# A change to a kernel

A Trainium2 kernel in raw Bass. Each change is traced through the code before it is run; then its result is given, and at the end why.

## The inputs

From the reference program:

~~~python
kernel_name = 'mk_gnn_preln_d2_gnn_r8_e1ab3c'
~~~

The reference program's inputs, by name, type and shape:

~~~text
x: float32 [12500, 32]
src: int32 [200000]
dst: int32 [200000]
edge_attr_16: float32 [200000, 16]
L0_gnn_Wf1: float32 [80, 64]
L0_gnn_bf1: float32 [64]
L0_gnn_Wf2: float32 [64, 64]
L0_gnn_bf2: float32 [64]
L0_gnn_Wn1: float32 [64, 64]
L0_gnn_bn1: float32 [64]
L0_gnn_Wn2: float32 [64, 32]
L0_gnn_bn2: float32 [32]
~~~

## The kernel

This version passes the check below. Parts that the changes do not touch are left out, as marked.

~~~python
from contextlib import ExitStack
import concourse.bass as bass
from concourse import mybir
P = 128
F32 = mybir.dt.float32
BF16 = mybir.dt.bfloat16
I32 = mybir.dt.int32
U32 = mybir.dt.uint32
ALU = mybir.AluOpType
ACT = mybir.ActivationFunctionType
AX = mybir.AxisListType.X
N, D, E, EA, HID = 12500, 32, 200000, 16, 64
NB = -(-N // P)
U = 4
R = 4
NBP = -(-(NB + 1) // (2 * U)) * 2 * U
NG = NBP // U
W = U * R
NI = -(-(-(-E // P) + NB) // W)
J = NI * W
EP = (-(-E // P) + W) * P
NP, NC = 125, E // 125
# ... lines 23 to 26 left out
JC = J // 4
DA, DB, HC = 13, 8, 800
EA_PARTS = 8
H3 = 3 * D
SW = 4
TW = -(-(-(-E // P)) // W)
# ... lines 33 to 39 stand in the diff
        self.eng, self.sem, self.n, self.base, self.tick = eng, sem, 0, 0, tick
    def link(self, ins):
        self.n += 1
        ins.then_inc(self.sem, 1)
        return self.n
    def wait(self, mark=None):
        self.eng.wait_ge(self.sem, self.base + (self.n if mark is None else mark))
        if self.tick is not None:
            self.eng.sem_inc(self.tick, 1)
    def step(self, ins):
        self.link(ins)
        self.wait()
def bcast(ap, n):
# ... lines 53 to 59 stand in the diff
        def sem(name):
            return ctx.enter_context(nc.semaphore(name))
        def sems(name, n):
            return [sem(f"{name}{i}") for i in range(n)]
        def dram(name, shape, dt=F32):
            return nc.dram_tensor(name, shape, dt).ap()
        by_d_sd = dram("by_d_sd", [EP, 2], I32)
# ... lines 67 to 73 stand in the diff
        iota_h = sb("iota_h", [P, P], BF16)
        iota_blk1 = sb("iota_blk1", [P, NB])
        ones = sb("ones", [P, P])
        ident = sb("ident", [P, P])
        before = sb("before", [P, P])
# ... lines 79 to 81 left out
        ident_h = sb("ident_h", [P, P], BF16)
        thr_row = sb("thr_row", [P, NB + 1])
# ... lines 84 to 89 left out
        hsum = sb("hsum", [DA * 8, DB])
# ... lines 91 to 98 stand in the diff
        wn1 = sb("wn1", [HID, HID])
        bn1c = sb("bn1c", [2 * HID, 1])
        wn2 = sb("wn2", [2 * HID, 2, D])
        bn2r = sb("bn2r", [1, D])
        xs = sb("xs", [P, NBP, D])
# ... lines 104 to 114 stand in the diff
        srec = [rest[:, w * W * REC:(w + 1) * W * REC].rearrange("p (t c) -> p t c", c=REC) for w in range(SW)]
        at_ = SW * W * REC
        accs = rest[:, at_:at_ + 2 * U * ACC].rearrange("p (k u c) -> p k u c", k=2, u=U)
# ... lines 118 to 127 left out
        wide = sb("wide", [P, 2, J])
        wide_flat = wide[:, :, :].rearrange("p k j -> p (k j)")
        A_, B_ = DA * HC // 2, DB * HC // 2
# ... lines 131 to 137 stand in the diff
        blk_i = tmp_flat[0:NP, 0:NC].bitcast(I32)
        digits = tmp_flat[0:NP, NC:2 * NC].bitcast(BF16).rearrange("p (k c) -> p k c", k=2)
        nblk = tmp_flat[0:NP, NC:NC + NC // 2].bitcast(BF16)
        later = tmp_flat[0:NP, NC + NC // 2:2 * NC].bitcast(BF16)
# ... lines 142 to 145 left out
        lt = sb("lt", [NP, NB + 1])
        first_i = sb("first_i", [NP, 1], I32)
        first_f = sb("first_f", [NP, 1])
# ... lines 149 to 169 left out
        blk = [sched[32 * k:32 * k + 1, :] for k in (2, 3)]
# ... lines 171 to 177 left out
        ohd_h = sb("ohd_h", [P, 2, U, P], BF16)
# ... lines 179 to 182 left out
        oht = sb("oht", [P, 2, U, P])
# ... lines 184 to 192 stand in the diff
        s_oh = [ohd[:, 0, :, :], ohd[:, 1, :, :], oht[:, 0, :, :], oht[:, 1, :, :]]
        src_row = sb("src_row", [P, SW, W])
        didx = sb("didx", [P, SW, W, 2], I32)
        h2g = ring_flat[:, LN_:LN_ + RING * W * D].rearrange("p (t f) -> p t f", f=D)
# ... lines 197 to 213 left out
        pb = [ctx.enter_context(nc.psum_tensor(f"bank{i}", [P, 512], F32)) for i in range(8)]
        x_in, w_in, nat_in = sem("x_in"), sem("w_in"), sem("nat_in")
        by_d_copied, ea_first, tail_written = sem("by_d_copied"), sem("ea_first"), sem("tail_written")
        tails_set = sem("tails_set")
        consts = sem("consts")
# ... lines 219 to 226 stand in the diff
        ld_nat, gs_ready = sems("ld_nat", 8), sem("gs_ready")
        hd_ps, cmb_ready, ohd32_ready = sem("hd_ps"), sem("cmb_ready"), sem("ohd32_ready")
        b1_ready = sem("b1_ready")
        hot_ready, hist_ps, hexp_ready, ncol_ps, ncol_ready = sem("hot_ready"), sem("hist_ps"), sem("hexp_ready"), sem("ncol_ps"), sem("ncol_ready")
        first_in, lt_ready, row_ps, row_ready, rows_in = sem("first_in"), sem("lt_ready"), sem("row_ps"), sem("row_ready"), sem("rows_in")
        start_ready = sem("start_ready")
        n_ready, tiles_ready, tend_ready = sem("n_ready"), sem("tiles_ready"), sem("tend_ready")
        ge_ready, sched_ps, sched_read, sched_done = sem("ge_ready"), sem("sched_ps"), sem("sched_read"), sem("sched_done")
        viol_ready, viol_in, flag_ready = sem("viol_ready"), sem("viol_in"), sem("flag_ready")
        fb_ld, fb_sc = sem("fb_ld"), sems("fb_sc", EA // 2 + 1)
        ld_sd, ld_ea, gat, sct = sems("ld_sd", R), sems("ld_ea", R), sems("gat", R), sems("sct", R)
# ... lines 238 to 240 left out
        pool_tick, act_tick, pe_tick, dve_tick = sem("pool_tick"), sem("act_tick"), sem("pe_tick"), sem("dve_tick")
# ... lines 242 to 253 left out
        gathered = sem("gathered")
# ... lines 255 to 274 left out
        def rounds_of(eng, n, body):
            body(0, True, False)
            with eng.Fori(1, n - 1) as i:
                body(i, False, False)
            body(n - 1, False, True)
        def span(eng, a, b, body):
            if b - a == 1:
                body(a, False, False)
            else:
                with eng.Fori(a, b) as i:
                    body(i, False, False)
        def ea_part(c):
            n = EP // EA_PARTS
            return tuple(t[:, c * n:(c + 1) * n].rearrange("f (a e) -> f a e", e=n // 16) for t in (by_d_ea, ea))
        @block.sync
# ... lines 290 to 313 stand in the diff
                        sp.wait_ge(relu_ready, i * R + r + 1 - R)
                    for u in range(U):
# ... lines 316 to 324 stand in the diff
            sp.dma_start(records[E:EP - W * P, :], tail_rec[0:EP - W * P - E, :]).then_inc(tail_written, 16)
            sp.dma_start(records[EP - W * P:EP, :].rearrange("(t p) f -> p t f", p=P), bcast_mid(tail_rec[:, :], W)).then_inc(tail_written, 16)
            with sp.Fori(1, NTW // 8) as s:
# ... lines 328 to 334 stand in the diff
            sp.wait_ge(tail_written, 32)
            def load_records(i, first, last):
                for w in range(SW):
                    at = nc.values_load_multi_w_load_instructions(
                        window[0:1, bass.ds(i * SW + w, 1)], engines=[sp.engine], min_val=0, max_val=EP - W * P,
                        skip_runtime_bounds_check_because="the schedule clamps it to this range")[1][0]
                    if not first:
                        sp.wait_ge(ssum_ready, (i * SW + w + 1) * R - SW * R)
                    sp.dma_start(srec[w], records[bass.ds(at, W * P), :].rearrange("(t p) c -> p t c", p=P)).then_inc(ld_srec[w], 16)
            rounds_of(sp, NI // SW, load_records)
            sp.wait_ge(h2_ready, 1)
            sp.dma_start(h2_rows.rearrange("(b p) f -> p b f", p=P), h[:, :, :]).then_inc(h2_written, 16)
            def load_dst(i, first, windows=SW):
                for w in range(windows):
                    if not first:
                        sp.wait_ge(gh[w], 16 * W * i)
# ... lines 351 to 356 left out
            sp.wait_ge(all_added, 1)
            sp.dma_start(out[0:N_FULL * P, :].rearrange("(b p) f -> p b f", p=P), xs[:, 0:N_FULL, :]).then_inc(y_out, 16)
# ... lines 359 to 366 stand in the diff
            ea_cols = ea[:, 0:E].rearrange("f (p c) -> p f c", p=NP)
            last_at = pool.to_reg(EA * EP - 1)
# ... lines 369 to 376 left out
            own.wait()
# ... lines 378 to 451 left out
        def _(pool):
# ... lines 453 to 476 left out
            pool.wait_ge(by_d_copied, 16)
            pool.wait_ge(flag_ready, 1)
            unsorted_edges = pool.value_load(flag[0:1, 0:1], min_val=0, max_val=1 << 20)
            with pool.If(unsorted_edges > 0):
                pool.wait_ge(ea_first, 16)
# ... lines 482 to 487 left out
            with nc.allow_non_contiguous_dma(reason="one index of each row"):
                pool.dma_start(first_i[:, :], by_d_sd[0:E, :].rearrange("(p c) k -> p c k", p=NP)[:, 0, 1:2]).then_inc(first_in, 16)
            pool.wait_ge(row_ready, 1)
# ... lines 491 to 511 stand in the diff
                pool.sem_inc(pool_tick, 1)
                pool.wait_ge(relu_ready, i * R + r + 1)
                pool.sem_inc(pool_tick, 1)
                for u in range(U):
                    nc.gpsimd.indirect_dma_start(
                        out=records, out_offset=bass.IndirectOffsetOnAxis(ap=pos[:, r, u:u + 1].bitcast(U32), axis=0),
                        in_=rec[:, r, u, :], in_offset=None, bounds_check=end, oob_is_err=False).then_inc(sct[r], 16)
# ... lines 519 to 533 stand in the diff
            def src_one_hots(i, first, last):
                for w in range(SW):
                    pool.wait_ge(src_rows_ready, i * SW + w + 1)
                    pool.sem_inc(pool_tick, 1)
                    nc.gpsimd.tensor_copy(src_row[:, w, :], pairs[:, bass.ds((i * SW + w) * W, W), 0]).then_inc(src_row_copied, 1)
# ... lines 539 to 575 left out
        def _(act):
            def copy_attributes(c):
                to, of = ea_part(c)
                act.dma_start(to, of).then_inc(ea_first if c == 0 else ea_copied, 16)
            act.dma_start(xs[:, 0:NB, :], x.rearrange("p (b f) -> p b f", f=D)).then_inc(x_in, 16)
            act.dma_start(by_d_sd.rearrange("(p c) f -> p (c f)", p=EP // P), sd.rearrange("(p c) f -> p (c f)", p=EP // P)).then_inc(by_d_copied, 16)
# ... lines 582 to 586 left out
            nc.scalar.activation(wf2T[:, :], pb[6][0:HID, 0:ACC], ACT.Copy).then_inc(wf2T_ready, 1)
# ... lines 588 to 593 left out
                copy_attributes(c)
# ... lines 595 to 639 stand in the diff
            def hidden(i, r, first):
                v = i * R + r + 1
                act.wait_ge(pre_ready, v)
                pre = pb[2][:, :].rearrange("p (u c) -> p u c", u=U)
                if not (first and r == 0):
                    act.wait_ge(sum_ready, v - 1)
                nc.scalar.activation(rf[:, :, 0:HID], pre[:, :, 0:HID], ACT.Relu)
                if not first:
                    act.wait_ge(sct[r], 16 * U * i)
                    act.sem_inc(act_tick, 1)
                nc.scalar.copy(rec[:, r, :, HID + 1:REC].bitcast(I32), rec_i[:, r, :, :])
                nc.scalar.activation(rec[:, r, :, 0:HID], pre[:, :, HID:P], ACT.Relu).then_inc(relu_ready, 1)
            def edges(i, first, last):
                for r in range(R):
                    hidden(i, r, first)
                    if r < R - 1:
                        transposed(i, r + 1)
                        expanded(i, r + 1)
                    elif not last:
                        transposed(i + 1, 0)
                        expanded(i + 1, 0)
# ... lines 661 to 663 left out
            def record_indices(i, first, last):
                for w in range(SW):
                    act.wait_ge(ld_srec[w], 16 * (i + 1))
                    act.sem_inc(act_tick, 1)
                    for r in range(R):
                        j0 = (i * SW + w) * W + r * U
                        at = four(act, e0[0], j0, W - 1)
# ... lines 671 to 683 left out
            nc.scalar.activation(stat[:, 1, :], stat[:, 1, :], ACT.Sqrt).then_inc(std2_ready, 1)
        @block.tensor
        def _(pe):
            def histogram(m):
                pe.wait_ge(hot_ready, m + 1)
# ... lines 689 to 694 left out
            nc.tensor.transpose(pb[6][0:HID, 0:ACC], wf2e[:, :], ident[0:ACC, 0:ACC]).then_inc(wf2T_ps, 1)
# ... lines 696 to 716 stand in the diff
                nc.tensor.matmul(pb[7][0:NB, 482:483], upto[0:NB, 0:NB], tile_col[:, 3:4], start=True, stop=True).then_inc(tend_ready, 1)
            def schedule(k, c):
                n = 1 - k
                w = n * (J // JC) + c
                if c == 0:
# ... lines 722 to 767 stand in the diff
                pe.wait_ge(ohd_ready, v)
                pe.sem_inc(pe_tick, 1)
                for u in range(U):
                    ins = nc.tensor.transpose(oht_ps[:, u * P:(u + 1) * P], ohd_h[:, r % 2, u, :], ident_h[:, :])
                ins.then_inc(tp_ready, 1)
            def expand(i, r, very_first=False):
                v = i * R + r + 1
                at = four(pe, blk[1], i * W + r * U, NB)
                if not very_first:
                    pe.wait_ge(cmb_ready, v - 1)
                    pe.sem_inc(pe_tick, 1)
                pe.wait_ge(oht_ready, v)
                pe.sem_inc(pe_tick, 1)
                for u in range(U):
# ... lines 782 to 801 stand in the diff
                o = ohs[:, r % 2, :, :]
                if not (first and r == 0):
                    pe.wait_ge(q_read, v - 1)
                    pe.sem_inc(pe_tick, 1)
# ... lines 806 to 812 left out
            def sums(i, r, first):
                v = i * R + r + 1
                if not (first and r == 0):
                    pe.wait_ge(acc_done, v - 1)
                    pe.sem_inc(pe_tick, 1)
                pe.wait_ge(relu_ready, v)
                pe.sem_inc(pe_tick, 1)
                pe.wait_ge(ohd32_ready, v)
# ... lines 821 to 849 stand in the diff
                    for r in range(R):
                        v = (i * SW + w) * R + r + 1
                        pe.wait_ge(soh_ready, v)
                        pe.sem_inc(pe_tick, 1)
                        pe.wait_ge(phot_ready, v)
                        pe.sem_inc(pe_tick, 1)
# ... lines 856 to 859 left out
            pe.wait_ge(relu_ready, NI * R)
            pe.wait_ge(acc_done, NI * R)
            rounds_of(pe, NI // SW, sum_records)
            nc.tensor.matmul(pb[7][:, 0:D], ones[0:1, :], bn2r[:, :], start=True, stop=True).then_inc(b1_ready, 1)
# ... lines 864 to 901 left out
            def sum_neighbours(i, first, last):
                for w in range(SW):
                    at = window_of(pe, ring_slot, (i * SW + w) * W, RING * W - 1)
# ... lines 905 to 917 left out
        def _(dve):
# ... lines 919 to 930 left out
            def scale_relu(std_sem):
                dve.wait_ge(std_sem, 1)
                own.step(nc.vector.reciprocal(stat[:, 0, :], stat[:, 1, :]))
                own.step(nc.vector.tensor_tensor(h[:, :, :], h[:, :, :], bcast(stat[:, 0, :], D), ALU.mult))
                return nc.vector.tensor_scalar(h[:, :, :], h[:, :, :], 0.0, None, ALU.max)
# ... lines 936 to 954 left out
            mean_of(own, xs, slice(0, NBP))
            dve.wait_ge(viol_in, 16)
            own.step(nc.vector.reduce_sum(flag_f[:, :], viol_row[:, :], axis=AX))
# ... lines 958 to 971 stand in the diff
            def digit_one_hots(m):
                cols = slice(m * HC, (m + 1) * HC)
                for a in range(DA):
                    nc.vector.tensor_scalar(hot_a[m][:, :, a, :], digits[:, 0, cols].rearrange("p (g k) -> p g k", k=8), float(a), None, ALU.is_equal)
# ... lines 976 to 986 stand in the diff
            nc.vector.scalar_tensor_tensor(start_col[:, :], row_f[:, :], float(NC), in_row[:, :], op0=ALU.mult, op1=ALU.add).then_inc(start_ready, 1)
            dve.wait_ge(start_ready, 1)
            for n, k in enumerate((1, 0)):
# ... lines 990 to 993 left out
                else:
# ... lines 995 to 997 left out
                    nc.vector.tensor_tensor(hexp[:, :, :], pick[:, :, :], bcast_mid(hsum[:, :], DA), ALU.mult).then_inc(hexp_ready, 1)
# ... lines 999 to 1005 left out
                own.wait()
# ... lines 1007 to 1010 left out
                nc.vector.tensor_tensor(tile_col[:, 3:4], tile_col[:, 3:4], edge_col[:, 3:4], ALU.mult).then_inc(tiles_ready, 1)
# ... lines 1012 to 1017 left out
                nc.vector.tensor_scalar(ge[:, :], jrow[:, :], tend[:, k:k + 1], None, ALU.is_ge).then_inc(ge_ready, 1)
# ... lines 1019 to 1028 stand in the diff
                    own.step(nc.vector.tensor_scalar(e0[k][:, :], e0f[:, :], top, None, ALU.min))
                    nc.vector.tensor_scalar(gs_row, e0[k][:, :], 7, RG - 1, ALU.arith_shift_right, ALU.bitwise_and).then_inc(gs_ready, 1)
                    dve.sem_inc(sched_done, 1)
                else:
# ... lines 1033 to 1035 left out
                    own.link(nc.vector.tensor_copy(window[:, :], first_))
                    own.step(nc.vector.tensor_tensor(steps[:, :, 1:W], steps[:, :, 1:W], bcast(first_, W - 1), ALU.subtract))
# ... lines 1038 to 1045 stand in the diff
                return [small[:, r % 2, m, :] for m in range(7)]
            def dst_row(i, r):
# ... lines 1048 to 1051 left out
                chain.wait(floats)
                row = chain.link(nc.vector.tensor_tensor(dloc, sdf[:, r % 2, :, 1], base_row[1][:, bass.ds(i * W + r * U, U)], ALU.subtract))
                return row
            def dst_one_hot(r, row):
                dloc, clamp, valid, key, off, skey, _ = small_of(r)
                chain.wait(row)
# ... lines 1058 to 1071 left out
            def add_step(dst, at, src, width, u):
                to = dst[:, bass.ds(at[u], 1), :].rearrange("p a c -> p (a c)")
# ... lines 1074 to 1088 left out
            def add_and_prepare(i, r, first, ahead):
                v = i * R + r + 1
                at = four(dve, blk[1], i * W + r * U, NB)
# ... lines 1092 to 1104 left out
                chain.wait(added)
                add_step(acc, at, pb[3], ACC, 3).then_inc(acc_done, 1)
            assert U == 4
            per = R * (8 + 3 + 3)
            def edges(i, first, last):
                chain.n, chain.base = FRONT, i * per
                for r in range(R):
                    positions(i, r, first)
                    ahead = (i, r + 2) if r < R - 2 else None if last else (i + 1, r + 2 - R)
                    add_and_prepare(i, r, first, ahead)
                assert last or chain.n == FRONT + per, (chain.n, FRONT, per)
            for r in range(2):
# ... lines 1117 to 1123 stand in the diff
            dve.wait_ge(pre_ready, NI * R)
# ... lines 1125 to 1135 left out
            def records_summed(i, first, last):
                schain.n = 0
                added = None
                for w in range(SW):
                    at = window_of(dve, blk[0], (i * SW + w) * W, NB)
# ... lines 1141 to 1183 left out
            def nodes(i, first, last):
# ... lines 1185 to 1191 left out
                for k in range(2):
                    to = xs[:, bass.ds((i * 2 + k) * U, U), :]
# ... lines 1194 to 1200 left out
            def neighbour_one_hot(i, w, r, u):
                col = bass.ds((i * SW + w) * W + r * U + u, 1)
                ins = nc.vector.tensor_tensor(s_oh[r][:, u, :], iota128[:, :], pairs[:, col, 0].broadcast_to([P, P]), ALU.is_equal)
                if u == U - 1:
                    ins.then_inc(noh_ready, 1)
            def neighbours(i, first, last):
                gchain.n = 0
                added = None
                for w in range(SW):
                    at = window_of(dve, blk[0], (i * SW + w) * W, NB)
# ... lines 1211 to 1236 left out
            rounds_of(dve, NI // SW, neighbours)
            dve.sem_inc(all_added, 1)
N_W = 7
# ... lines 1240 to 1245 stand in the diff
    from concourse.bass_utils import run_bass_kernel_spmd
    nc = bacc.Bacc("TRN2", target_bir_lowering=False, num_devices=1)
    w = {name: np.asarray(inputs[f"L0_gnn_{name}"]) for name in ("Wf1", "bf1", "Wf2", "bf2", "Wn1", "bn1", "Wn2", "bn2")}
# ... lines 1249 to 1258 stand in the diff
        wn2[k * HID:(k + 1) * HID, k, :] = w["Wn2"]
    sd = np.zeros((EP, 2), inputs["src"].dtype)
    sd[0:E, 0], sd[0:E, 1], sd[E:EP, 1] = inputs["src"], inputs["dst"], FAR
    ea = np.zeros((EA, EP), np.float32)
# ... lines 1263 to 1269 stand in the diff
    for name, a in laid.items():
        a = np.ascontiguousarray(a)
# ... lines 1272 to 1277 left out
~~~

## The check

Each version is built for the chip and then run in the instruction-level simulator with its race detector on. The run must end, and the outputs must be finite and agree with the reference within bounds. A version can fail by a data race, a semaphore race, a deadlock, NaN or inf, wrong values, a read of memory that it has not written, or a refusal by the build. The simulator fills memory that was never written with NaN and refuses most reads of bytes that still belong to an earlier tile.

## Change 1, to the kernel above

~~~diff
--- before.py
+++ after.py
@@ -33,7 +33,7 @@
 RING = 16
 RG = 8 * W
 NTW = TW
-assert NI % 8 == 0 and NTW % 8 == 2 and RG >= NB - 1 + 3 * U
+assert NI % 8 == 0 and NTW % 8 == 2
 assert E % 125 == 0 and JC <= 512 and J % 4 == 0 and NI % SW == 0 and TW < NI - SW and EP >= TW * W * P and EP // P - W < TW * W
 class Chain:
     def __init__(self, eng, sem, tick=None):
@@ -53,7 +53,7 @@
     return ap.unsqueeze(2).broadcast_to([ap.shape[0], ap.shape[1], n])
 def bcast_mid(ap, n):
     return ap.unsqueeze(1).broadcast_to([ap.shape[0], n, ap.shape[1]])
-def build(nc, x, sd, ea, w12_in, w3_in, wf2e_in, wn1_in, bn1_in, wn2_in, bn2_in, out):
+def build(nc, x, sd, ea, wdst_in, wsrc_in, wf2e_in, wn1_in, bn1_in, wn2_in, bn2_in, out):
     with ExitStack() as ctx:
         def sb(name, shape, dt=F32):
             return ctx.enter_context(nc.sbuf_tensor(name, shape, dt))
@@ -67,7 +67,7 @@
         by_d_ea = dram("by_d_ea", [EA, EP])
         fb_rows = dram("fb_rows", [NP, NB])
         fb_cols = dram("fb_cols", [NP, NB])
-        t2_rows = dram("t2_rows", [NBP * P, P])
+        h3_rows = dram("h3_rows", [NBP * P, H3], BF16)
         records = dram("records", [EP, REC])
         h2_rows = dram("h2_rows", [NBP * P, D])
         iota128 = sb("iota128", [P, P])
@@ -91,8 +91,8 @@
         hexp = sb("hexp", [DA * 8, DA, DB])
         ncol = sb("ncol", [NB, 1])
         tail_rec = sb("tail_rec", [P, REC])
-        w12 = sb("w12", [P, U, P])
-        w3 = sb("w3", [H3 + 1 + EA, P])
+        wdst = sb("wdst", [H3, P])
+        wsrc = sb("wsrc", [H3 + 1 + EA, P])
         wf2e = sb("wf2e", [ACC, HID])
         wf2T = sb("wf2T", [HID, ACC])
         wflow = sb("wflow", [ACC, 2, 2 * HID])
@@ -104,11 +104,13 @@
         stat = sb("stat", [P, 2, NBP])
         h3 = sb("h3", [P, NBP, H3], BF16)
         ring_flat = sb("ring", [P, RG * P])[:, :]
-        ring = ring_flat.rearrange("p (t c) -> p t c", c=P)
+        hring = ring_flat[:, 0:RG * H3 // 2].bitcast(BF16).rearrange("p (t c) -> p t c", c=H3)
         LN_ = NBP * D
         h = ring_flat[:, 0:LN_].rearrange("p (b f) -> p b f", f=D)
         lnt = ring_flat[:, LN_:2 * LN_].rearrange("p (b f) -> p b f", f=D)
         rest = ring_flat[:, 2 * LN_:RG * P]
+        cmb_dst = rest[0:H3, 0:2 * U * P].rearrange("p (k u n) -> p k u n", k=2, u=U)
+        assert RG * H3 // 2 <= 2 * LN_
         acc = sb("acc", [P, NBP, ACC])
         acc_flat = acc[:, :, :].rearrange("p b c -> p (b c)")
         jrow = sb("jrow", [NB, J])[:, :]
@@ -131,7 +133,6 @@
         hot_a = [t[0:NP, :].bitcast(BF16).rearrange("p (g a k) -> p g a k", a=DA, k=8)
                  for t in (ring_flat[:, LN_:LN_ + A_], ring_flat[:, LN_ + A_:LN_ + 2 * A_])]
         hot_b = [t[0:NP, :].bitcast(BF16).rearrange("p (b c) -> p b c", b=DB) for t in (acc_flat[:, 0:B_], wide_flat[:, 0:B_])]
-        ln_tmp = acc_flat[:, B_:B_ + LN_].rearrange("p (b f) -> p b f", f=D)
         assert LN_ + 2 * A_ <= RG * P and B_ + LN_ <= NBP * ACC and B_ <= 2 * J and NC == 2 * HC and HC % 8 == 0
         base_row = [wide[:, k, :] for k in range(2)]
         tmp_flat = acc_flat[:, B_:B_ + LN_]
@@ -184,9 +185,6 @@
         oht_h = oht[:, 0, :, :].rearrange("p u n -> p (u n)").bitcast(BF16).rearrange("p (k u n) -> p k u n", k=2, u=U)
         cmb_all = sb("cmb", [P, R, U, P])
         cmb = cmb_all[0:H3 + 1 + EA, :, :, :]
-        t2s = cmb_all[:, 0:2, :, :]
-        before_b = ohd_h[:, :, :, :].rearrange("p k u n -> p (k u n)").bitcast(F32)
-        hs, hT = (before_b[:, m * 2 * P:(m + 1) * 2 * P].rearrange("p (k n) -> p k n", k=2) for m in range(2))
         rf = sb("rf", [P, U, ACC])
         junk_d = ohd[:, :, :, :].rearrange("p k u n -> p (k u n)")[:, 0:NC // 2].bitcast(BF16)
         ge = oht[:, :, :, :].rearrange("p k u n -> p (k u n)")[0:NB, 0:J // 2].bitcast(BF16)
@@ -219,8 +217,7 @@
         pool_own, dve_own = sem("pool_own"), sem("dve_own")
         rearranged = sem("rearranged")
         var_ready, std_ready, h_ready = sem("var_ready"), sem("std_ready"), sem("h_ready")
-        hs_ready, hsT_ready, hT_ready, tab_ready = sem("hs_ready"), sem("hsT_ready"), sem("hT_ready"), sem("tab_ready")
-        t2s_ready, t2_written = sem("t2s_ready"), sems("t2_written", 2)
+        h3_written, base_copied, srcT_ps = sem("h3_written"), sem("base_copied"), sem("srcT_ps")
         r1_ready, r2_ready, hi_ready, mid_ready, lo_ready = sem("r1_ready"), sem("r2_ready"), sem("hi_ready"), sem("mid_ready"), sem("lo_ready")
         ea_copied = sem("ea_copied")
         ones_set = sem("ones_set")
@@ -290,24 +287,14 @@
         def _(sp):
             sp.dma_start(nat[:, :, :], sd[0:E, :].rearrange("(p c) k -> p c k", p=NP)).then_inc(nat_in, 16)
             sp.dma_start(row_next[0:NP - 1, :], sd[0:E, :].rearrange("(p c) k -> p c k", p=NP)[1:NP, 0, :]).then_inc(nat_in, 16)
-            for to, of in ((w12[:, :, :].rearrange("p u c -> p (u c)"), w12_in), (w3[:, :], w3_in), (wf2e[:, :], wf2e_in), (wn1[:, :], wn1_in),
+            for to, of in ((wdst[:, :], wdst_in), (wsrc[:, :], wsrc_in), (wf2e[:, :], wf2e_in), (wn1[:, :], wn1_in),
                            (bn1c[:, :], bn1_in), (wn2[:, :, :].rearrange("p k f -> p (k f)"), wn2_in), (bn2r[:, :], bn2_in)):
                 sp.dma_start(to, of).then_inc(w_in, 16)
-            def store_t2(i, first, last):
-                for k in range(2):
-                    sp.wait_ge(t2s_ready, i * 2 + k + 1)
-                    sp.dma_start(t2_rows[bass.ds((i * 2 + k) * (U * P), U * P), :].rearrange("(u p) f -> p u f", p=P),
-                                 t2s[:, k, :, :]).then_inc(t2_written[k], 16)
-            rounds_of(sp, NG // 2, store_t2)
-            sp.wait_ge(sched_done, 1)
-            sp.wait_ge(rearranged, 1)
-            sp.wait_ge(by_d_copied, 16)
-            sp.wait_ge(ea_first, 16)
             def load_sources(i, m):
                 sp.dma_start(sidx[:, m, :, :], by_d_sd[bass.ds(i * (W * P), W * P), :].rearrange("(t p) k -> p t k", p=P)).then_inc(ld_nat[m], 16)
             def load_edges(i, m, first, sources):
                 if sources:
-                    load_sources(i + 1, (m + 1) % 8)
+                    load_sources(i + 2, (m + 2) % 8)
                 for r in range(R):
                     at = four(sp, e0[1], i * W + r * U, EP - W * P)
                     if not first:
@@ -316,9 +303,16 @@
                         sp.dma_start(rec_i[:, r, u, :], by_d_sd[bass.ds(at[u], P), :]).then_inc(ld_sd[r], 16)
                     for u in range(U):
                         sp.dma_start(cmb[H3 + 1:H3 + 1 + EA, r, u, :], by_d_ea[:, bass.ds(at[u], P)]).then_inc(ld_ea[r], 16)
+            sp.wait_ge(rearranged, 1)
+            sp.wait_ge(by_d_copied, 16)
             load_sources(0, 0)
-            for k in range(2):
-                sp.wait_ge(t2_written[k], 16 * (NG // 2))
+            load_sources(1, 1)
+            sp.wait_ge(hi_ready, 1)
+            sp.wait_ge(mid_ready, 1)
+            sp.wait_ge(lo_ready, 1)
+            sp.dma_start(h3_rows.rearrange("(b p) f -> p b f", p=P), h3[:, :, :]).then_inc(h3_written, 16)
+            sp.wait_ge(sched_done, 1)
+            sp.wait_ge(ea_first, 16)
             for m in range(8):
                 load_edges(m, m, m == 0, True)
             sp.wait_ge(ea_copied, 16 * (EA_PARTS - 1))
@@ -328,7 +322,7 @@
                 for m in range(8):
                     load_edges(s * 8 + m, m, False, True)
             for m in range(8):
-                load_edges(NTW // 8 * 8 + m, m, False, m < NTW % 8 - 1)
+                load_edges(NTW // 8 * 8 + m, m, False, m < NTW % 8 - 2)
             sp.wait_ge(sched_done, 2)
             for r in range(R):
                 sp.wait_ge(sct[r], 16 * U * NI)
@@ -359,8 +353,7 @@
             sp.dma_start(out[N_FULL * P:N, :], xs[0:N_TAIL, N_FULL, :]).then_inc(y_out, 16)
             sp.wait_ge(y_out, 32)
             sp.wait_ge(h2_written, 16)
-            for k in range(2):
-                sp.wait_ge(t2_written[k], 16 * (NG // 2))
+            sp.wait_ge(h3_written, 16)
         FB_STEPS = 15
         def rearrange_edges(pool):
             sd_cols = sd[0:E, :].rearrange("(p c) k -> p c k", p=NP)
@@ -491,21 +484,19 @@
             nc.gpsimd.indirect_dma_start(
                 out=rows, out_offset=None, in_=by_d_sd[0:E, :].rearrange("(p c) k -> p (c k)", p=NP),
                 in_offset=bass.IndirectOffsetOnAxis(ap=row_i[:, :].bitcast(U32), axis=0)).then_inc(rows_in, 16)
-            for k in range(2):
-                pool.wait_ge(t2_written[k], 16 * (NG // 2))
             pool.wait_ge(rearranged, 1)
             nc.gpsimd.memset(cmb[H3:H3 + 1, :, :, :], 1.0).then_inc(ones_set, 1)
-            pool.wait_ge(mid_ready, 1)
             pool.wait_ge(hist_ps, 2)
-            pool.wait_ge(sched_done, 2)
+            pool.wait_ge(h3_written, 16)
             end = pool.to_reg(E - 1)
-            def gather_t2(s, m, r):
+            assert RG >= NB - 1 + U * LEAD
+            def gather_h3(s, m, r):
                 if r == 0:
                     pool.wait_ge(ld_nat[m], 16 * (s + 1))
                     pool.sem_inc(pool_tick, 1)
                 for u in range(U):
                     nc.gpsimd.indirect_dma_start(
-                        out=ring[:, m * W + r * U + u, :], out_offset=None, in_=t2_rows,
+                        out=hring[:, m * W + r * U + u, :], out_offset=None, in_=h3_rows,
                         in_offset=bass.IndirectOffsetOnAxis(ap=sidx[:, m, r * U + u, 0:1].bitcast(U32), axis=0)).then_inc(gat[r], 16)
             def scatter_records(i, r):
                 pool.wait_ge(pos_ready, i * R + r + 1)
@@ -519,15 +510,15 @@
             def edges(s, gathers):
                 for m in range(8):
                     for r in range(R):
-                        m2, r2 = m + (r + 2) // R, (r + 2) % R
+                        m2, r2 = m + (r + LEAD) // R, (r + LEAD) % R
+                        scatter_records(s * 8 + m, r)
                         if m2 < gathers:
-                            gather_t2(s + m2 // 8, m2 % 8, r2)
-                        scatter_records(s * 8 + m, r)
-            gather_t2(0, 0, 0)
-            gather_t2(0, 0, 1)
-            edges(0, 9)
+                            gather_h3(s + m2 // 8, m2 % 8, r2)
+            for g in range(LEAD):
+                gather_h3(0, g // R, g % R)
+            edges(0, 10)
             with pool.Fori(1, NTW // 8) as s:
-                edges(s, 9)
+                edges(s, 10)
             edges(NTW // 8, NTW % 8)
             pool.wait_ge(pre_ready, NI * R)
             pool.wait_ge(sum_ready, NI * R)
@@ -595,45 +586,27 @@
             act.wait_ge(var_ready, 1)
             nc.scalar.activation(stat[:, 1, :], stat[:, 1, :], ACT.Sqrt).then_inc(std_ready, 1)
             act.wait_ge(h_ready, 1)
-            def stage_h(i, k, first):
-                if not first:
-                    act.wait_ge(hsT_ready, i * 2 + k - 1)
-                    act.sem_inc(act_tick, 1)
-                nc.scalar.activation(hs[:, k, :].rearrange("p (u f) -> p u f", u=U), h[:, bass.ds((i * 2 + k) * U, U), :], ACT.Copy).then_inc(hs_ready, 1)
-            def tables(i, first, last):
-                for k in range(2):
-                    act.wait_ge(hsT_ready, i * 2 + k + 1)
-                    nc.scalar.activation(hT[:, k, :], pb[k][:, 0:P], ACT.Copy).then_inc(hT_ready, 1)
-                if not last:
-                    for k in range(2):
-                        stage_h(i + 1, k, False)
-                for k in range(2):
-                    act.wait_ge(tab_ready, i * 2 + k + 1)
-                    act.sem_inc(act_tick, 1)
-                    if not first:
-                        act.wait_ge(t2_written[k], 16 * i)
-                        act.sem_inc(act_tick, 1)
-                    nc.scalar.activation(t2s[:, k, :, :].rearrange("p u c -> p (u c)"), pb[2 + k][:, :], ACT.Copy).then_inc(t2s_ready, 1)
-            for k in range(2):
-                stage_h(0, k, True)
-            tables(0, True, False)
             nc.scalar.activation(h3[:, :, 0:D], h, ACT.Copy).then_inc(hi_ready, 1)
-            span(act, 1, 8, tables)
             act.wait_ge(r1_ready, 1)
-            nc.scalar.activation(h3[:, :, D:2 * D], ln_tmp, ACT.Copy).then_inc(mid_ready, 1)
-            span(act, 8, NG // 2 - 1, tables)
-            tables(NG // 2 - 1, False, True)
+            nc.scalar.activation(h3[:, :, D:2 * D], h, ACT.Copy).then_inc(mid_ready, 1)
             act.wait_ge(r2_ready, 1)
-            nc.scalar.activation(h3[:, :, 2 * D:H3], ln_tmp, ACT.Copy).then_inc(lo_ready, 1)
+            nc.scalar.activation(h3[:, :, 2 * D:H3], h, ACT.Copy).then_inc(lo_ready, 1)
+            for n, k in enumerate((1, 0)):
+                for c in range(J // JC):
+                    act.wait_ge(sched_ps, n * (J // JC) + c + 1)
+                    nc.scalar.activation(base_row[k][:, c * JC:(c + 1) * JC], pb[6][:, 0:JC], ACT.Copy).then_inc(base_copied, 1)
             def transposed(i, r):
                 v = i * R + r + 1
                 act.wait_ge(tp_ready, v)
                 nc.scalar.activation(oht_h[:, r % 2, :, :].rearrange("p u n -> p (u n)"), oht_ps, ACT.Copy).then_inc(oht_ready, 1)
             def expanded(i, r):
                 v = i * R + r + 1
+                act.wait_ge(srcT_ps, v)
+                act.sem_inc(act_tick, 1)
+                nc.scalar.activation(cmb[0:H3, r, :, :].rearrange("p u n -> p (u n)"), pb[5][0:H3, :], ACT.Copy)
                 act.wait_ge(hd_ps, v)
                 act.sem_inc(act_tick, 1)
-                nc.scalar.activation(cmb[0:H3, r, :, :].rearrange("p u n -> p (u n)"), pb[1][0:H3, :], ACT.Copy).then_inc(cmb_ready, 1)
+                nc.scalar.activation(cmb_dst[:, r % 2, :, :].rearrange("p u n -> p (u n)"), pb[1][0:H3, :], ACT.Copy).then_inc(cmb_ready, 1)
                 act.wait_ge(ohd_ready, v)
                 act.sem_inc(act_tick, 1)
                 nc.scalar.activation(ohd[:, r % 2, :, :], ohd_h[:, r % 2, :, :], ACT.Copy).then_inc(ohd32_ready, 1)
@@ -696,21 +669,6 @@
             pe.wait_ge(wf2T_ready, 1)
             nc.tensor.matmul(pb[6][0:ACC, 0:HID], wf2T[:, :], wn1[:, :], start=True, stop=True).then_inc(wflow_ps, 1)
             pe.wait_ge(wflow_ready, 1)
-            def transpose_h(i, k):
-                pe.wait_ge(hs_ready, i * 2 + k + 1)
-                nc.tensor.transpose(pb[k][:, 0:P], hs[:, k, :], ident[:, :]).then_inc(hsT_ready, 1)
-            def tables(i, first, last):
-                for k in range(2):
-                    if not first:
-                        pe.wait_ge(t2s_ready, i * 2 + k - 1)
-                        pe.sem_inc(pe_tick, 1)
-                    pe.wait_ge(hT_ready, i * 2 + k + 1)
-                    for u in range(U):
-                        ins = nc.tensor.matmul(pb[2 + k][:, u * P:(u + 1) * P], hT[:, k, :], w12[:, u, :], start=True, stop=True)
-                    ins.then_inc(tab_ready, 1)
-                if not last:
-                    for k in range(2):
-                        transpose_h(i + 1, k)
             def tile_counts(k):
                 n = 1 - k
                 pe.wait_ge(tiles_ready, n + 1)
@@ -722,46 +680,30 @@
                     pe.wait_ge(ge_ready, n + 1)
                 if w > 0:
                     pe.wait_ge(sched_read, w)
+                    pe.sem_inc(pe_tick, 1)
+                    pe.wait_ge(base_copied, w)
                 cols = ge[:, c * JC:(c + 1) * JC]
                 nc.tensor.matmul(pb[6][:, 0:JC], c128[:, :], cols, start=True, stop=True)
                 nc.tensor.matmul(pb[7][0:1, HCOL:HCOL + JC], slack_h[:, k:k + 1], cols, start=True, stop=True).then_inc(sched_ps, 1)
             pe.wait_ge(lt_ready, 1)
             nc.tensor.matmul(pb[7][0:NB + 1, 484:485], lt[:, :], ones[0:NP, 0:1], start=True, stop=True).then_inc(row_ps, 1)
-            transpose_h(0, 0)
-            transpose_h(0, 1)
-            tables(0, True, False)
-            span(pe, 1, 4, tables)
             histogram(0)
-            tables(4, False, False)
             histogram(1)
             pe.wait_ge(start_ready, 1)
             nc.tensor.matmul(pb[7][0:NB, 481:482], ident[0:NB + 1, 1:NB + 1], start_col[:, :], start=True, stop=True).then_inc(n_ready, 1)
-            tables(5, False, False)
             tile_counts(1)
-            tables(6, False, False)
-            schedule(1, 0)
-            schedule(1, 1)
-            tables(7, False, False)
-            schedule(1, 2)
-            schedule(1, 3)
-            tables(8, False, False)
+            for c in range(J // JC):
+                schedule(1, c)
             pe.wait_ge(hexp_ready, 1)
             nc.tensor.matmul(pb[7][0:NB, 483:484], hexp[:, :, :].rearrange("p a b -> p (a b)")[:, 0:NB], ones[0:DA * 8, 0:1],
                              start=True, stop=True).then_inc(ncol_ps, 1)
-            tables(9, False, False)
             pe.wait_ge(ncol_ready, 1)
             nc.tensor.matmul(pb[7][:, 0:NB], ncol[:, 0:1].broadcast_to([NB, P]), before[0:NB, 0:NB], start=True, stop=True)
             nc.tensor.matmul(pb[7][0:NB, 480:481], before[0:NB, 0:NB], ncol[:, :], start=True, stop=True)
             nc.tensor.matmul(pb[7][0:NB, 481:482], upto[0:NB, 0:NB], ncol[:, :], start=True, stop=True).then_inc(n_ready, 1)
-            tables(10, False, False)
             tile_counts(0)
-            tables(11, False, False)
-            schedule(0, 0)
-            schedule(0, 1)
-            tables(12, False, True)
-            schedule(0, 2)
-            schedule(0, 3)
-            pe.wait_ge(t2s_ready, NG)
+            for c in range(J // JC):
+                schedule(0, c)
             q = pb[4][:, 0:(U + 1) * NB].rearrange("p (u b) -> p u b", b=NB)
             def transposes(i, r):
                 v = i * R + r + 1
@@ -782,20 +724,25 @@
                     ins = nc.tensor.matmul(pb[1][0:H3, u * P:(u + 1) * P], h3[:, bass.ds(at[u], 1), :].rearrange("p a c -> p (a c)"), oht_h[:, r % 2, u, :],
                                            start=True, stop=True)
                 ins.then_inc(hd_ps, 1)
-            def hidden(i, r, gathered):
-                v = i * R + r + 1
+            def transpose_sources(i, r, gathered):
                 at = four(pe, gs_row, i * W + r * U, RG - 1)
                 if gathered:
                     pe.wait_ge(gat[r], 16 * U * (i + 1))
                     pe.sem_inc(pe_tick, 1)
+                for u in range(U):
+                    ins = nc.tensor.matmul(pb[5][0:H3, u * P:(u + 1) * P], hring[:, bass.ds(at[u], 1), :].rearrange("p a c -> p (a c)"), ident_h[:, :],
+                                           start=True, stop=True)
+                ins.then_inc(srcT_ps, 1)
+            def hidden(i, r):
+                v = i * R + r + 1
                 pe.wait_ge(ld_ea[r], 16 * U * (i + 1))
                 pe.sem_inc(pe_tick, 1)
                 pe.wait_ge(cmb_ready, v)
                 pe.sem_inc(pe_tick, 1)
                 for u in range(U):
                     p = pb[2][:, u * P:(u + 1) * P]
-                    nc.tensor.matmul(p, ident[:, :], ring[:, bass.ds(at[u], 1), :].rearrange("p a c -> p (a c)"), start=True, stop=False)
-                    ins = nc.tensor.matmul(p, cmb[:, r, u, :], w3[:, :], start=False, stop=True)
+                    nc.tensor.matmul(p, cmb_dst[:, r % 2, u, :], wdst[:, :], start=True, stop=False)
+                    ins = nc.tensor.matmul(p, cmb[:, r, u, :], wsrc[:, :], start=False, stop=True)
                 ins.then_inc(pre_ready, 1)
             def counts(i, r, first):
                 v = i * R + r + 1
@@ -821,29 +768,32 @@
                 for u in range(U):
                     ins = nc.tensor.matmul(pb[3][:, u * ACC:(u + 1) * ACC], ohd[:, r % 2, u, :], rf[:, u, :], start=True, stop=True)
                 ins.then_inc(sum_ready, 1)
-            def edges(i, first, last, gathered=True):
+            def edges(i, first, last, gathered=True, next_gathered=True):
                 for r in range(R):
-                    hidden(i, r, gathered)
-                    if r < R - 1:
-                        transposes(i, r + 1)
-                    elif not last:
-                        transposes(i + 1, 0)
+                    hidden(i, r)
+                    j, k, more = (i, r + 1, gathered) if r < R - 1 else (i + 1, 0, next_gathered)
+                    if not last or r < R - 1:
+                        transposes(j, k)
+                        transpose_sources(j, k, more)
                     counts(i, r, first)
-                    if r < R - 1:
-                        expand(i, r + 1)
-                    elif not last:
-                        expand(i + 1, 0)
+                    if not last or r < R - 1:
+                        expand(j, k)
                     sums(i, r, first)
             pe.wait_ge(ones_set, 1)
+            pe.wait_ge(sched_read, 2 * (J // JC))
+            pe.wait_ge(base_copied, 2 * (J // JC))
+            pe.wait_ge(sched_done, 2)
             transposes(0, 0)
+            transpose_sources(0, 0, True)
             pe.wait_ge(lo_ready, 1)
             expand(0, 0, True)
             edges(0, True, False)
-            with pe.Fori(1, NTW) as i:
+            with pe.Fori(1, NTW - 1) as i:
                 edges(i, False, False)
+            edges(NTW - 1, False, False, True, False)
             with pe.Fori(NTW, NI - 1) as i:
-                edges(i, False, False, False)
-            edges(NI - 1, False, True, False)
+                edges(i, False, False, False, False)
+            edges(NI - 1, False, True, False, False)
             def sum_records(i, first, last):
                 for w in range(SW):
                     at = window_of(pe, e0[0], (i * SW + w) * W, W - 1)
@@ -958,14 +908,18 @@
             nc.vector.tensor_copy(flag[:, :], flag_f[:, :]).then_inc(flag_ready, 1)
             spread_of(own, xs, slice(0, NBP), lnt)
             nc.vector.tensor_scalar(stat[:, 1, :], stat[:, 1, :], 1.0 / D, 1e-5, ALU.mult, ALU.add).then_inc(var_ready, 1)
-            dve.wait_ge(first_in, 16)
-            own.step(nc.vector.tensor_copy(first_f[:, :], first_i[:, :]))
-            nc.vector.tensor_scalar(lt[:, :], thr_row[0:NP, :], first_f[:, 0:1], None, ALU.is_gt).then_inc(lt_ready, 1)
-            scale_relu(std_ready).then_inc(h_ready, 1)
             own.step(nc.vector.tensor_scalar(blk_i, nat[:, :, 0], 10, None, ALU.arith_shift_right))
             own.step(nc.vector.tensor_copy(digits[:, 0, :], blk_i))
             own.step(nc.vector.tensor_scalar(blk_i, nat[:, :, 0], 7, 7, ALU.arith_shift_right, ALU.bitwise_and))
             own.step(nc.vector.tensor_copy(digits[:, 1, :], blk_i))
+            dve.wait_ge(std_ready, 1)
+            own.step(nc.vector.reciprocal(stat[:, 0, :], stat[:, 1, :]))
+            scaled = own.link(nc.vector.tensor_tensor(h[:, :, :], h[:, :, :], bcast(stat[:, 0, :], D), ALU.mult))
+            dve.wait_ge(first_in, 16)
+            own.step(nc.vector.tensor_copy(first_f[:, :], first_i[:, :]))
+            nc.vector.tensor_scalar(lt[:, :], thr_row[0:NP, :], first_f[:, 0:1], None, ALU.is_gt).then_inc(lt_ready, 1)
+            own.wait(scaled)
+            nc.vector.tensor_scalar(h[:, :, :], h[:, :, :], 0.0, None, ALU.max).then_inc(h_ready, 1)
             dve.wait_ge(row_ps, 1)
             own.step(nc.vector.tensor_scalar(row_f[:, :], pb[7][0:NB + 1, 484:485], -1.0, 0.0, ALU.add, ALU.max))
             nc.vector.tensor_copy(row_i[:, :], row_f[:, :]).then_inc(row_ready, 1)
@@ -976,11 +930,13 @@
                 for b in range(DB):
                     ins = nc.vector.tensor_scalar(hot_b[m][:, b, :], digits[:, 1, cols], float(b), None, ALU.is_equal)
                 ins.then_inc(hot_ready, 1)
+            dve.wait_ge(hi_ready, 1)
+            nc.vector.tensor_tensor(h, h, h3[:, :, 0:D], ALU.subtract).then_inc(r1_ready, 1)
             digit_one_hots(0)
+            dve.wait_ge(r1_ready, 1)
+            dve.wait_ge(mid_ready, 1)
+            nc.vector.tensor_tensor(h, h, h3[:, :, D:2 * D], ALU.subtract).then_inc(r2_ready, 1)
             digit_one_hots(1)
-            dve.wait_ge(hot_ready, 2)
-            dve.wait_ge(hi_ready, 1)
-            nc.vector.tensor_tensor(ln_tmp, h, h3[:, :, 0:D], ALU.subtract).then_inc(r1_ready, 1)
             dve.wait_ge(rows_in, 16)
             own.step(nc.vector.tensor_scalar(junk_d[0:NB + 1, :], rows.rearrange("p (c k) -> p c k", k=2)[:, :, 1], thr_col[:, 0:1], 0.0, ALU.is_lt, ALU.add,
                                              accum_out=in_row[:, :]))
@@ -1019,10 +975,10 @@
                 for c in range(J // JC):
                     dve.wait_ge(sched_ps, n * (J // JC) + c + 1)
                     s = slice(c * JC, (c + 1) * JC)
-                    nc.vector.tensor_copy(base_row[k][:, s], pb[6][:, 0:JC])
                     nc.vector.tensor_scalar(blk[k][:, s], pb[6][0:1, 0:JC], 1.0 / P, None, ALU.mult)
                     nc.vector.tensor_copy(e0f[:, s], pb[7][0:1, HCOL:HCOL + JC]).then_inc(sched_read, 1)
                 dve.wait_ge(sched_read, (n + 1) * (J // JC))
+                dve.wait_ge(base_copied, (n + 1) * (J // JC))
                 own.step(nc.vector.scalar_tensor_tensor(e0f[:, :], jrow[0:1, :], float(P), e0f[:, :], op0=ALU.mult, op1=ALU.add))
                 top = float(EP - W * P)
                 if k == 1:
@@ -1038,8 +994,6 @@
                     own.step(nc.vector.tensor_scalar(steps[:, :, 0:1], steps[:, :, 0:1], 0.0, None, ALU.mult))
                     nc.vector.tensor_scalar(e0[k][:, :], e0f[:, :], 1.0 / P, None, ALU.mult).then_inc(sched_done, 1)
             dve.wait_ge(sched_done, 2)
-            dve.wait_ge(mid_ready, 1)
-            nc.vector.tensor_tensor(ln_tmp, ln_tmp, h3[:, :, D:2 * D], ALU.subtract).then_inc(r2_ready, 1)
             chain = Chain(dve, dve_d)
             q = pb[4][:, 0:(U + 1) * NB].rearrange("p (u b) -> p u b", b=NB)
             def small_of(r):
@@ -1117,7 +1071,6 @@
                 src_one_hot(r, dst_one_hot(r, dst_row(0, r)))
             FRONT = chain.n
             assert FRONT == 16
-            dve.wait_ge(lo_ready, 1)
             own.step(nc.vector.memset(acc[:, :, :], 0.0))
             rounds(dve, edges)
             schain = Chain(dve, dve_s)
@@ -1240,6 +1193,7 @@
 HCOL = 64
 FILL_FIRST, FILL_ROUND = 24, 2
 DVE_HOT, POOL_HOT = (0, 2), (1, 3)
+LEAD = 7
 def kernel(**inputs):
     import numpy as np
     import concourse.bacc as bacc
@@ -1249,10 +1203,7 @@
     first, second, edge = w["Wf1"][0:D], w["Wf1"][D:2 * D], w["Wf1"][2 * D:2 * D + EA]
     x = np.zeros((NB * P, D), np.float32)
     x[0:N] = inputs["x"]
-    w12 = np.zeros((P, U, P), np.float32)
-    for u in range(U):
-        w12[u * D:(u + 1) * D, u, :] = np.concatenate([second, first], axis=1)
-    as_dst = np.concatenate([first, second], axis=1)
+    as_src, as_dst = np.concatenate([second, first], axis=1), np.concatenate([first, second], axis=1)
     twice = np.concatenate([w["bf1"], w["bf1"]])[None, :]
     wn2 = np.zeros((2 * HID, 2, D), np.float32)
     for k in range(2):
@@ -1263,7 +1214,7 @@
     ea[:, 0:E] = np.asarray(inputs["edge_attr_16"]).T
     laid = {"x": x.reshape(NB, P, D).transpose(1, 0, 2).reshape(P, NB * D),
             "sd": sd, "ea": ea,
-            "w12": w12.reshape(P, U * P), "w3": np.concatenate([as_dst, as_dst, as_dst, twice, np.concatenate([edge, edge], axis=1)], axis=0),
+            "wdst": np.concatenate([as_dst] * 3, axis=0), "wsrc": np.concatenate([as_src, as_src, as_src, twice, np.concatenate([edge, edge], axis=1)], axis=0),
             "wf2e": np.concatenate([w["Wf2"], w["bf2"][None, :]], axis=0), "wn1": w["Wn1"],
             "bn1": np.concatenate([w["bn1"], w["bn1"]])[:, None], "wn2": wn2.reshape(2 * HID, 2 * D), "bn2": w["bn2"][None, :]}
     arrays, args = {}, []
~~~

### Trace

1. The hunks, in order.
 - The RG assert loses its lead term, and a new assert `RG >= NB - 1 + U * LEAD` sits in the pool block.
 - `t2_rows` becomes bf16 `h3_rows`. `w12`/`w3` become `wdst`/`wsrc`. `ring` becomes bf16 `hring`, and `cmb_dst` is placed in `rest`.
 - `ln_tmp`, `t2s`, `hs`, `hT` and their semaphores go. `h3_written`, `base_copied`, `srcT_ps` come.
 - SP stores h3 once and loads sources two windows ahead.
 - Pool gathers h3 rows seven groups ahead (`LEAD = 7`), after the scatter.
 - ACT loses `tables`, splits `h` in place, copies `base_row` from `pb[6]`, and copies `pb[5]` and `pb[1]` in `expanded`.
 - PE loses `tables`, gains `transpose_sources` on `pb[5]`, and schedules back to back.
 - DVE moves the digits, the scaling and the residuals. The host side gets new weights.

2. Sizes. NB = 98, NBP = 104, W = 16, RG = 128, LN_ = 3328, NI = 104, J = 1664, JC = 416, H3 = 96. `hring` covers ring columns 0..6143, and 6144 <= 6656 holds. `cmb_dst` covers 6656..7679. `hot_a[0]` covers 3328..8527.

3. Does `hring` overwrite live data? Pool waits `hist_ps` 2, so PE has read `hot_a`. It also waits `h3_written` 16, which follows SP's waits for `hi_ready`, `mid_ready` and `lo_ready`, so the last ACT read of `h` is over. Closed by those two waits.

4. Does `cmb_dst` meet `hot_a[0]` or `srec`? ACT writes it after `hd_ps` 1, and PE reaches that matmul after both histograms; the TensorE page states that matmuls complete in program order. `srec` loads come after `sp.wait_ge(sct[r], 16 * U * NI)`; the scatters follow `relu_ready`, which follows `pre_ready`. Both sides are ordered. Reuse of half `r % 2` at v+2: ACT waits `hd_ps`, and PE issues that expand after hidden of v, so the old half has been read.

5. The in-place residual: ACT reads `h`, `hi_ready`; DVE subtracts, `r1_ready`; ACT reads, `mid_ready`; DVE waits `r1_ready` and `mid_ready`, subtracts, `r2_ready`; ACT reads, `lo_ready`. A strict alternation. `own.wait(scaled)` guards the ReLU after the multiply.

6. `base_row` against `hot_b[1]` in `wide`: ACT writes after `sched_ps`, which PE raises behind histogram 1. DVE reads `base_row` after `base_copied` 4 and 8. PE rewrites `pb[6]` for w > 0 after `sched_read` w and `base_copied` w. No write meets a read.

7. However, ACT reads `pb[6][:, 0:JC]` and DVE reads `pb[6][0:1, 0:JC]`, both on the same `sched_ps` value and neither waiting for the other. The PSUM page of the Trainium skill counts two reads from different engines in one bank and quadrant as a collision. Both accesses are reads, so the bytes carry no race; whether the check's detector takes read against read is not settled by the printed lines. This stays a possible fault.

8. `pb[5]`: PE writes it for v+1 after hidden of v, which waited `cmb_ready` v; ACT's `pb[5]` copy precedes that increment in ACT's queue. `cmb[0:H3, r]` is rewritten for the next window after PE's hidden of that r. The bank behind `oht_ps` is in left-out lines.

9. Is the ring slot free at the new lead? After scatter q, ReLU q is complete, so steps up to tile 4q+3 are read. Group q+7 writes tiles 4q+28..4q+31 over 4q-100..4q-97. The last reader of tile 4q-97 is step 4q-97+97 = 4q. The required sum 97 + 28 = 125 <= 128 holds, matching the assert. The ring capacity is right.

10. Source indices: gathers reach group q+7. At m = 7, r = 3, m2 = 7 + 10//4 = 9, under 10, so window s * 8 + 9 is needed. SP's `load_edges` of window i loads i+2, and windows 0 and 1 come first. The tail has NTW % 8 = 2, so the `m < 0` test loads none more; TW = ceil(1563/16) = 98, and the last loaded is window 97. The indices are covered. At window 0 the scatter of group 0 is followed by gather group 7 (window 1), which is loaded before any wait on h3.

11. Now the completion semaphores. `gat = sems("gat", R)` is unchanged: four semaphores, indexed by r. Each group issues U = 4 indirect DMAs with `.then_inc(gat[r], 16)`. PE waits `pe.wait_ge(gat[r], 16 * U * (i + 1))`.
 - Before the change: gathers ran two groups ahead. Group g+4 was issued behind the scatter of g+1, so behind `relu_ready` g+2. PE had long since passed its wait for group g. One group per semaphore was in flight.
 - After: `for g in range(LEAD)` issues groups 0..6 at once, so groups 0 and 4 both add to `gat[0]`, 1 and 5 to `gat[1]`, 2 and 6 to `gat[2]`.

12. Does anything put group 0's completion or PE's wait before group 4's increments? Pool's only wait between them is `ld_nat[1]` >= 16, an index load by SP. `relu_ready` is first waited in `scatter_records(0, 0)`, after all seven groups. So 8 DMAs can bring `gat[0]` to 128 while PE waits for 64.

13. Can the queue order save it? The DMA page says that DMAs on one queue are not ordered in completion, and that two in flight on one semaphore can let a wait for the earlier one pass early. Three gathers of group 0 plus one of group 4 make 64; PE would then read `hring[:, 0..3]` with one tile unfinished.

14. Middle trip: after scatter q Pool issues group q+7 on `gat[(q+3) % 4]`. Its predecessor there is q+3. `relu_ready` q+1 only shows that groups up to q were consumed, so q+3 may still be unwaited. The pattern recurs in every window. The last trips, with gathers up to group 391, behave alike.

15. Other semaphores: `ld_nat[m]` is reused only eight windows later, after Pool has waited and the scatters have passed. `ld_sd[r]` and `ld_ea[r]` are reissued behind `relu_ready`. `h3_written` has one producer. Only `gat` breaks the rule.

16. Deadlock: Pool's seven initial groups need SP's first two source loads and `h3_written`, none of which waits on Pool's gathers. PE's `sched_done` 2 needs ACT's copies, which need `r2_ready` only. No cycle appears.

17. Ranking: the overlapping `gat` increments exist on every schedule, since seven groups are issued over four semaphores with no wait on consumption. The read-with-read on `pb[6]` comes earlier but is uncertain as a fault. The forecast is a semaphore race on `gat[0]`, at the PE wait for 64.

Verdict before the run: it fails with a semaphore race (chance of passing: 23 in 100).

### Result

The version failed with a data race.

~~~text
PsumBankConflict: PSUM bank conflict (core 0): Activation READ(bank6) and the earlier DVE READ(bank6) both use PSUM bank 6, partitions 0-31, and nothing orders them: the earlier instruction is DVE instruction #93 and engine Activation is only synchronized with DVE instructions through #92.
Prior Instruction I-19939 : DVE TensorScalarPtr wait:S[sched_ps]>=1 out=[dt.int32@sched_set+159744:[[1664, 1], [1, 416]]] in=[dt.float32@bank6_set:[[512, 1], [1, 416]], 0.0078125] op0=AluOpType.mult reverse0=False op1=AluOpType.bypass reverse1=False apply_transpose=False is_tensor_scalar_addr=False is_scalar_tensor_tensor=False is_tensor_tensor_scan=False negate_second_output=False 
Current Instruction I-9034 : ACT Activation wait:S[sched_ps]>=1 out=[dt.float32@wide_set+1664:[[3328, 128], [1, 416]]] in=[dt.float32@bank6_set:[[512, 128], [1, 416]], 0, 1, 0] func=ActivationFunctionType.Copy  update:S[base_copied]++1
~~~

## Trying a fix

Step 7 found it: ACT I-9034, behind `sched_ps` >= 1, reads `pb[6]` while DVE #93, I-19939, may read it; ACT is ordered only through DVE #92. `sched_read` follows both DVE reads and supplies the order. Steps 12 and 14 show `gat` unordered likewise; it is mended too.

~~~diff
--- before.py
+++ after.py
@@ -492,4 +492,7 @@
             assert RG >= NB - 1 + U * LEAD
             def gather_h3(s, m, r):
+                if m or not isinstance(s, int) or s:
+                    pool.wait_ge(gat[r], 16 * U * (s * 8 + m))
+                    pool.sem_inc(pool_tick, 1)
                 if r == 0:
                     pool.wait_ge(ld_nat[m], 16 * (s + 1))
@@ -594,5 +597,5 @@
             for n, k in enumerate((1, 0)):
                 for c in range(J // JC):
-                    act.wait_ge(sched_ps, n * (J // JC) + c + 1)
+                    act.wait_ge(sched_read, n * (J // JC) + c + 1)
                     nc.scalar.activation(base_row[k][:, c * JC:(c + 1) * JC], pb[6][:, 0:JC], ACT.Copy).then_inc(base_copied, 1)
             def transposed(i, r):
~~~

DVE raises `sched_read` without needing `base_copied` of that chunk, so ACT's new wait makes no cycle, and PE still awaits both. Pool now sees all 64 increments of a `gat[r]` group before it issues the next, so PE's count cannot be filled early. That wait needs only DMA completions, and seven groups of lead remain. The remaining risk is a later fault in banks or overlays that left-out lines place, such as the one behind `oht_ps`. Chance of passing: 66 in 100.

The patched version passed the check.

The run confirms that the bank conflict is gone and that no other fault stops the check; the patched version was not run on a chip. The patch cures the fault. It gives up ACT's overlap with DVE's `pb[7]` read as well as with the `pb[6]` one. `LEAD = 7` stays, but group q+7 now waits until group q+3 has landed. No run tested this `gat` wait alone, so no run shows that it is needed; it rests on steps 11 to 14 and the DMA page's rule.

## Why change 1 failed

Two engines may not access one PSUM bank and quadrant at once, reads against reads included. The rule comes from the message and from the PSUM page of the Trainium skill. Before the change DVE made both `pb[6]` reads itself, in its own queue.

A chip can be harmed too. The skill page measured ScalarE read with VectorE read as a `PSUM_COLLISION` with mostly wrong data when the streams overlap, and one increment releases both here.

The trace in hindsight. Step 7 quoted the very pair and the right rule, then left it as "a possible fault" because "whether the check's detector takes read against read is not settled". Its sentence that "the bytes carry no race" because both accesses are reads is false for a chip: the page measured wrong data in colliding reads. The check's list does not name bank conflicts, but the result reports this one as a data race. The shared wait on `sched_ps` is printed, so the missing order holds on every schedule, and it comes before PE's first wait on `gat`. Step 17 therefore ranked it wrongly below the semaphore fault.

Steps 11 to 14 count correctly: with `LEAD = 7`, groups 0 and 4 both add to `gat[0]`, and three gathers of one plus one of the other make 64. No run reported that fault, since the check stopped earlier. The patched version orders it: Pool waits for the full count of the earlier groups on `gat[r]` before it issues the next, so each later increment follows those that PE's wait counts.

Step 16 is wrong that ACT's copies "need `r2_ready` only": each also waits for `sched_ps`, as step 7 says. PE's `sched_ps` needs none of Pool's h3 gathers, so its finding of no cycle stands.

To carry over. When one of several PSUM reads moves to another engine, check every remaining access to that bank and quadrant for an order between the two engines. Two readers of one PSUM bank and quadrant on different engines that the same semaphore value releases, with nothing else to order them, conflict even though neither writes.
